# A change to a kernel

A Trainium2 kernel in Tile for eight cores. Each change is traced through the code before it is run; then its result is given, and at the end why.

## The inputs

From the reference program:

~~~python
kernel_name = 'mk_prb_d1_jaxref_r8_1b6516'
~~~

The reference program's inputs, by name, type and shape, before any split over the cores:

~~~text
L0_attn_hidden_states: bfloat16 [8, 256, 256]
L0_attn_W_in: bfloat16 [256, 8512]
L0_attn_conv_w: bfloat16 [4352, 4]
L0_attn_conv_b: bfloat16 [4352]
L0_attn_A: bfloat16 [64]
L0_attn_D: bfloat16 [64]
L0_attn_dt_bias: bfloat16 [64]
L0_attn_norm_w: bfloat16 [4096]
L0_attn_W_out: bfloat16 [4096, 256]
L0_ffn_W1: bfloat16 [6, 1024, 256]
L0_ffn_B1: bfloat16 [6, 1024]
L0_ffn_W2: bfloat16 [6, 256, 1024]
L0_ffn_B2: bfloat16 [6, 256]
L0_ffn_LN_G: bfloat16 [5, 256]
L0_ffn_LN_B: bfloat16 [5, 256]
~~~

## The kernel

This version passes the check below.

~~~python
import numpy as np
import ml_dtypes
import concourse.bass as bass
import concourse.tile as tile
from concourse import mybir
from concourse.replica_groups import PhysicalAddress, get_dma_mask_from_physical, logical_to_physical_core_id
BF = mybir.dt.bfloat16
F32 = mybir.dt.float32
AF = mybir.ActivationFunctionType
OP = mybir.AluOpType
GROUPS = [list(range(8))]
EPS = 1e-5
def input_shard_spec():
    c8 = ("core_a", "core_b", "hbm")
    return {
        "L0_attn_hidden_states": (c8, None, None),
        "L0_ffn_W1": (None, c8, None),
        "L0_ffn_W2": (None, None, c8),
    }
def _consts():
    p = np.arange(128)
    ident = np.eye(128, dtype=np.float32)
    mask = (p[:, None] <= p[None, :]).astype(np.float32)
    neg = np.where(p[:, None] < p[None, :], -1e30, 0.0).astype(np.float32)
    sel = np.zeros((128, 8), np.float32)
    for i in range(128):
        if i % 32 < 24:
            sel[i, i % 8] = -1.0
    return np.concatenate([ident, mask, sel, neg, np.tile(np.eye(32, dtype=np.float32), (4, 1))], axis=1).astype(ml_dtypes.bfloat16)
LAT = 0.12
def _patterns():
    hi = (np.arange(512) % 128 >= 64).astype(np.float32)
    c = np.ones((128, 512), np.float32)
    c[27::32] = -1e30 * hi
    lo = np.broadcast_to((np.arange(256) % 128 < 64).astype(np.float32), (64, 256))
    return c.astype(ml_dtypes.bfloat16), np.ascontiguousarray(lo).astype(ml_dtypes.bfloat16)
class Job:
    __slots__ = ("eng", "cost", "fn", "deps", "alloc", "free", "prio", "aset", "batch", "lat", "end", "start", "n")
    def __init__(self, eng, cost, fn, deps, alloc, free, prio, aset, batch, lat):
        self.eng, self.cost, self.fn, self.deps = eng, cost, fn, [d for d in deps if d is not None]
        self.alloc, self.free, self.prio, self.aset, self.batch, self.lat = alloc, free, prio, aset, batch, lat
        self.end = self.start = None
class Plan:
    def __init__(self, slots):
        self.jobs = []
        self.slots = {k: [0.0] * n for k, n in slots.items()}
        self.left = {}
    def job(self, eng, cost, fn, deps=(), alloc=(), free=(), prio=50, aset=None, batch=None, lat=LAT):
        j = Job(eng, cost, fn, deps, alloc, free, prio, aset, batch, lat)
        j.n = len(self.jobs)
        self.jobs.append(j)
        if batch is not None:
            self.left[batch] = self.left.get(batch, 0) + 1
        return j
    def run(self):
        t_eng = {}
        cur_set, lock, mode = None, None, None
        todo, outs, wait, rdy = [], {}, {}, {}
        for j in self.jobs:
            ds = set(j.deps)
            wait[j] = len(ds)
            for d in ds:
                outs.setdefault(d, []).append(j)
            if not ds:
                todo.append(j)
                rdy[j] = 0.0
        order = []
        while todo:
            best = {}
            for j in todo:
                est = max(t_eng.get(j.eng, 0.0), rdy[j])
                ok = True
                for p in j.alloc:
                    if not self.slots[p]:
                        ok = False
                        break
                    est = max(est, min(self.slots[p]))
                if not ok:
                    continue
                key = est
                if j.eng == "P" and j.aset != mode:
                    key = est + 0.1
                if j.eng == "A":
                    if lock is not None and j.batch != lock and j.aset is not None:
                        continue
                    if j.aset is not None and j.aset != cur_set and j.batch is None:
                        key = est + 1.5
                b = best.get(j.eng)
                now = t_eng.get(j.eng, 0.0)
                k = (max(key, now + 0.15), j.prio, j.n)
                if b is None or k < b[0]:
                    best[j.eng] = (k, est, j)
            assert best, [(j.n, j.eng) for j in todo][:20]
            k, est, j = min(best.values(), key=lambda v: (v[1], v[0]))
            cost = j.cost
            if j.eng == "A" and j.aset is not None and j.aset != cur_set:
                cost += 1.29
                cur_set = j.aset
            if j.eng == "P" and j.aset != mode:
                cost += 0.11
                mode = j.aset
            if j.batch is not None:
                self.left[j.batch] -= 1
                lock = j.batch if self.left[j.batch] else None
            for p in j.alloc:
                self.slots[p].remove(min(self.slots[p]))
            j.start = est
            j.end = est + cost
            t_eng[j.eng] = j.end
            for p in j.free:
                self.slots[p].append(j.end + j.lat)
            todo.remove(j)
            order.append(j)
            for o in outs.get(j, ()):
                wait[o] -= 1
                if not wait[o]:
                    rdy[o] = max([0.0] + [d.end + (d.lat if d.eng != o.eng else 0.02) for d in o.deps])
                    todo.append(o)
        self.finish = max(j.end for j in order)
        for j in order:
            if j.fn is not None:
                j.fn()
        return order
def bc(ap, shape):
    return ap.to_broadcast(shape)
def kernel(tc: tile.TileContext, ins: dict, outs: list) -> None:
    nc = tc.nc
    V, S, G, T = nc.vector, nc.scalar, nc.gpsimd, nc.tensor
    x_in = ins["L0_attn_hidden_states"]
    Wi = ins["L0_attn_W_in"]
    out = outs[0]
    csg_d, ilo_d = (nc.inline_tensor(a, name=n) for a, n in zip(_patterns(), ("csg_d", "ilo_d")))
    cst_d = nc.inline_tensor(_consts(), name="cst_d")
    from contextlib import ExitStack
    es = ExitStack()
    with es:
        P = es.enter_context(tc.tile_pool(name="persist", bufs=1))
        WP = es.enter_context(tc.tile_pool(name="wp", bufs=4))
        R2 = es.enter_context(tc.tile_pool(name="rot", bufs=2))
        H1 = es.enter_context(tc.tile_pool(name="hp", bufs=1))
        DG = es.enter_context(tc.tile_pool(name="dgp", bufs=4))
        U4P = es.enter_context(tc.tile_pool(name="u4p", bufs=2))
        WQ = es.enter_context(tc.tile_pool(name="wqp", bufs=1))
        R3 = es.enter_context(tc.tile_pool(name="rot3", bufs=3))
        DR = es.enter_context(tc.tile_pool(name="dr", bufs=1, space=bass.MemoryType.DRAM))
        BIG = es.enter_context(tc.tile_pool(name="big", bufs=2, space=bass.MemoryType.PSUM))
        MED = es.enter_context(tc.tile_pool(name="med", bufs=2, space=bass.MemoryType.PSUM))
        FF = es.enter_context(tc.tile_pool(name="ff", bufs=2, space=bass.MemoryType.PSUM))
        SSDP = lambda n: 60 + 2 * n
        U4G = (3, 4, 6, 5, 7)
        plan = Plan({"U4": 1, "WQ": 1, "d4": 1, "WP": 4, "BIG": 2, "MED": 2, "FF": 2, "u": 3, "E": 3, "g1": 3, "dg": 4, "M": 2, "h": 1})
        J = plan.job
        pe = lambda cols: cols * 0.52e-3
        def pt(shape, dt, name):
            return P.tile(shape, dt, name=name)
        x0 = pt([128, 2, 256], BF, "x0")
        cst = pt([128, 424], BF, "cst")
        ident = cst[:, 0:128]
        mask = cst[:, 128:256]
        sel = cst[:, 256:264]
        neg = cst[:, 264:392]
        st1 = pt([124, 128], BF, "st1")
        st2 = pt([34, 512], BF, "st2")
        st4 = pt([128, 128], BF, "st4")
        st5 = pt([8, 128], BF, "st5")
        w4 = pt([128, 136], BF, "w4")
        I4 = cst[:, 392:424]
        st3 = pt([10, 128], BF, "st3")
        Ah = pt([64, 1], BF, "Ah")
        dtb = pt([64, 1], BF, "dtb")
        Dbc = pt([128, 64], BF, "Dbc")
        b2 = pt([6, 256], BF, "b2")
        wst = U4P.tile([128, 4, 1040], BF, tag="U4", name="U4")[:].rearrange("p g x -> p (g x)")
        w1s = wst[:, 0:1536].rearrange("p (i d) -> p i d", i=6)
        w2s = wst[:, 1536:3072].rearrange("p (i a h) -> p i a h", i=6, a=2)
        w16 = pt([128, 2, 320], BF, "w16")
        wo = pt([128, 32, 256], BF, "wo")
        ones = pt([128, 1], BF, "ones")
        zt = pt([128, 512], BF, "zt")
        neghalf = pt([128, 1], F32, "neghalf")
        identf = pt([64, 64], F32, "identf")
        xn = pt([128, 2, 256], BF, "xn")
        xnT = pt([128, 2, 256], BF, "xnT")
        pc = pt([128, 134], F32, "pc")
        cw = pt([128, 34, 4], BF, "cw")
        Dc = pt([128, 32], F32, "Dc")
        mine = {}
        wff = [pt([128, 8, 2, 4, 128], BF, f"wff{i}") for i in range(3)]
        dtT = pt([64, 256], F32, "dtT")
        Af = pt([64, 1], F32, "Af")
        csg = pt([128, 2, 256], BF, "csg")
        mov = pt([128, 2, 8, 256], BF, "mov")
        dtt = pt([128, 2, 64], F32, "dtt")
        xT = pt([128, 34, 256], BF, "xT")
        dtx = pt([128, 2, 4096], BF, "dtx")
        cbm = pt([128, 3, 128], BF, "cbm")
        sz = pt([128, 32, 256], BF, "sz")
        fin0 = pt([128, 2, 256], F32, "fin0")
        fin = xn
        csd = DR.tile([8, 4, 8, 256], BF, name="csd")
        yg = sz
        sq = xT
        b1c = pc[:, 0:48]
        cbc = pc[:, 48:82]
        nwc = pc[:, 82:114]
        gc = pc[:, 114:124]
        lbc = pc[:, 124:134]
        SP = nc.sync
        DL = 1.6
        gate = [None]
        def dma(**kw):
            ins_ = SP.dma_start(**kw)
            if gate[0] is not None:
                tc.add_manual_dep(ins_.ins, gate[0].name, mybir.DependencyInfo(
                    mybir.DependencyClass.Sync, mybir.DependencyReason.DATA), reason="send first")
                gate[0] = None
        def load(kb, fn, deps=(), alloc=(), prio=50, eng="SP", n=1):
            return J(eng, max(kb / 330.0, 0.75 * n), fn, deps, alloc, (), prio, lat=DL)
        j_x = load(128, lambda: dma(out=x0[:], in_=x_in[0].rearrange("(a p) d -> p a d", p=128)), prio=0)
        j_cst = load(100, lambda: dma(out=cst[:], in_=cst_d[:, :]), prio=1)
        small = []
        def ld_small():
            q = nc.scalar
            q.dma_start(st2[:], ins["L0_attn_conv_w"][:, :].rearrange("(r p) k -> r (p k)", p=128))
            q.dma_start(st1[48:82, :], ins["L0_attn_conv_b"][:].rearrange("(r p) -> r p", p=128))
            q.dma_start(st1[0:48, :], ins["L0_ffn_B1"][:, :].rearrange("i (r p) -> (i r) p", p=128))
            q.dma_start(st1[82:114, :], ins["L0_attn_norm_w"][:].rearrange("(r p) -> r p", p=128))
            q.dma_start(st1[114:124, :], ins["L0_ffn_LN_G"][:, :].rearrange("i (r p) -> (i r) p", p=128))
            q.dma_start(st3[:], ins["L0_ffn_LN_B"][:, :].rearrange("i (r p) -> (i r) p", p=128))
            q.dma_start(dtb[:], ins["L0_attn_dt_bias"][:].rearrange("(p o) -> p o", o=1))
            q.dma_start(Ah[:], ins["L0_attn_A"][:].rearrange("(p o) -> p o", o=1))
        j_sm = J("A", 0.6, ld_small, prio=0, lat=6.2)
        def ld_w12(j):
            dma(out=w2s[:, 2 * j:2 * j + 2].rearrange("p i a h -> p (i a) h"),
                in_=ins["L0_ffn_W2"][2 * j:2 * j + 2].rearrange("i (a p) h -> p (i a) h", p=128))
            dma(out=w1s[:, 2 * j:2 * j + 2], in_=ins["L0_ffn_W1"][2 * j:2 * j + 2].rearrange("i h d -> h i d"))
        Wv = Wi[:, :].rearrange("(a p) c -> p a c", p=128)
        wc = {}
        def ld_w(c):
            if c == 16:
                t = w16
                n = 320
            else:
                t = WP.tile([128, 2, 512], BF, tag="w", name="w")
                n = 512
            dma(out=t[:], in_=Wv[:, :, c * 512:c * 512 + n])
            wc[c] = t
        j_w = {}
        j_w12 = {}
        chunks = []
        ORD = [0, 2, 1, 3, 4, 6, 5, 7]
        for g in ORD:
            chunks += [8 + g, g]
        def ldw(c, prio):
            j_w[c] = load(264 if c < 16 else 165, lambda: ld_w(c), alloc=["WP"] if c < 16 else [], prio=prio)
        ldw(16, 3)
        j_w12[0] = load(264, lambda: ld_w12(0), prio=2, n=2)
        for k in range(4):
            ldw(chunks[k], 4 + k)
        j_b2 = load(6, lambda: dma(out=b2[:], in_=ins["L0_ffn_B2"][:, :]), prio=9)
        def ld_w4():
            cv = ins["L0_attn_conv_w"][:, :].rearrange("(G c) k -> G (c k)", c=32)
            dma(out=st4[:], in_=cv[0:128])
            dma(out=st5[:], in_=cv[128:136])
        j_st4 = load(40, ld_w4, prio=10, n=2)
        j_w12[1] = load(264, lambda: ld_w12(1), prio=9, n=2)
        for k in range(4, 8):
            ldw(chunks[k], 6 + k)
        j_w12[2] = load(264, lambda: ld_w12(2), prio=15, n=2)
        for k in range(8, 16):
            ldw(chunks[k], 12 + k)
        j_D = load(32, lambda: dma(out=Dbc[:], in_=ins["L0_attn_D"][:].partition_broadcast(128)), prio=17)
        j_wo = []
        for k in range(4):
            def f(k=k):
                dma(out=wo[:, 8 * k:8 * k + 8, :], in_=
                             ins["L0_attn_W_out"][1024 * k:1024 * (k + 1), :].rearrange("(r p) d -> p r d", p=128))
            j_wo.append(load(524, f, prio=40 + k))
        def consts():
            V.memset(ones[:], 1.0)
            V.memset(neghalf[:], -0.5)
            V.memset(zt[:], 0.0)
        j_c0 = J("V", 0.25, consts, prio=0)
        def f_warm():
            wt = BIG.tile([128, 2, 512], F32, tag="big", name="warm")
            for k in range(10):
                T.matmul(wt[:, k % 2, :], zt[:, 0:128], zt[:], start=True, stop=True)
        J("P", 4.3, f_warm, [j_c0], ["BIG"], ["BIG"], prio=0)
        def f_csg():
            dma(out=csg[:], in_=csg_d[:, :].rearrange("p (r t) -> p r t", r=2))
            dma(out=csd[:, 3, :, :], in_=ilo_d[:, :].rearrange("(g e) t -> g e t", g=8))
        j_csg = J("SP", 1.6, f_csg, prio=16)
        j_c1 = J("V", 0.1, lambda: V.tensor_copy(identf[:], cst[0:64, 0:64]), [j_cst], prio=5)
        def ve_of(var_ap, tag, scale):
            ve = R3.tile([128, 1], F32, tag="ve" + tag, name="ve")
            V.tensor_scalar(ve[:], var_ap, scale, EPS, OP.mult, OP.add)
            return ve
        def pow_of(ve, tag):
            rs = R3.tile([128, 1], F32, tag="rs" + tag, name="rs")
            G.tensor_tensor(rs[:], ve[:], neghalf[:], OP.pow)
            return rs
        def layernorm_jobs(src, dst, deps, prio, free=(), src_fn=None):
            box = {}
            def f1():
                s = src()
                st = R3.tile([128, 6], F32, tag="bst", name="bst")
                V.bn_stats(st[:], s)
                ag = R3.tile([128, 2], F32, tag="bag", name="bag")
                V.bn_aggr(ag[:], st[:])
                box["ag"] = ag
                box["ve"] = ve_of(ag[:, 1:2], "l", 1.0)
            def f2():
                box["rs"] = pow_of(box["ve"], "l")
            def f3():
                V.tensor_scalar(dst(), src(), box["ag"][:, 0:1], box["rs"][:], OP.subtract, OP.mult)
            a = J("V", 0.73, f1, deps, prio=prio)
            b = J("G", 0.51, f2, [a], prio=prio)
            return J("V", 0.45, f3, [b], free=free, prio=prio)
        j_xnT = []
        for a in range(2):
            ln = layernorm_jobs(lambda a=a: x0[:, a, :], lambda a=a: xn[:, a, :], [j_x, j_c0], 1)
            box = {}
            def ft(a=a, box=box):
                tp = FF.tile([128, 2, 128], BF, tag="ff", name="tp")
                for d in range(2):
                    T.transpose(tp[:, d, :], xn[:, a, 128 * d:128 * d + 128], ident)
                box["tp"] = tp
            jt = J("P", 0.2, ft, [ln, j_cst], ["FF"], prio=1)
            j_xnT.append(J("V", 0.25, lambda a=a, box=box: V.tensor_copy(xnT[:, :, 128 * a:128 * a + 128], box["tp"][:]),
                           [jt], free=["FF"], prio=1))
        def vecs():
            vp = MED.tile([128, 512], BF, tag="med", name="vp")
            T.transpose(vp[:, 0:124], st1[:, :], ident[0:124, 0:124])
            T.transpose(vp[:, 124:134], st3[:, :], ident[0:10, 0:10])
            st2v = st2[:].rearrange("r (p k) -> r k p", k=4)
            for k in range(4):
                T.transpose(vp[:, 134 + 34 * k:168 + 34 * k], st2v[:, k, :], ident[0:34, 0:34])
            B["vp"] = vp
        B = {}
        j_vp = J("P", 0.4, vecs, [j_sm, j_cst], ["MED"], prio=2)
        def vecs2():
            vp = B["vp"]
            V.tensor_copy(cw[:].rearrange("p r k -> p k r"), vp[:, 134:270].rearrange("p (k r) -> p k r", k=4))
            V.tensor_copy(pc[:], vp[:, 0:134])
        j_pc = J("V", 0.45, vecs2, [j_vp], free=["MED"], prio=2)
        def dcs():
            Dv = Dbc[:].rearrange("p (c two) -> p two c", two=2)
            V.tensor_copy(Dc[0:64, :], Dv[0:64, 0, :])
            V.tensor_copy(Dc[64:128, :], Dv[64:128, 1, :])
        j_dc = J("V", 0.3, dcs, [j_sm, j_D], prio=60)
        cc = es.enter_context(tc.collective(replica_groups=GROUPS, shared_outs=[w[:] for w in wff], sems=3)) if False else None
        j_ff = []
        bcs = {}
        for j in range(3):
            last = None
            cps = []
            for l in range(2):
                box = {}
                def f1(j=j, l=l, box=box):
                    i = 2 * j + l
                    wp = MED.tile([128, 4, 128], BF, tag="med", name="wp")
                    for d in range(2):
                        T.transpose(wp[:, d, :], w1s[:, i, 128 * d:128 * d + 128], ident)
                        T.transpose(wp[:, 2 + d, :], w2s[:, i, d, :], ident)
                    box["wp"] = wp
                def f2(j=j, l=l, box=box):
                    if l == 0:
                        mine[j] = R2.tile([128, 2, 4, 128], BF, tag="mine", name="mine")
                    V.tensor_copy(mine[j][:, l], box["wp"][:])
                jt = J("P", 0.28, f1, [j_w12[j], j_cst], ["MED"], ["U4"] if (j, l) == (2, 1) else (), prio=3)
                cps.append(J("V", 0.35, f2, [jt], free=["MED"], prio=3))
            def ft(j=j):
                if j == 0:
                    B["cc_cm"] = tc.collective(replica_groups=GROUPS, shared_outs=[w[:] for w in wff], sems=3)
                    B["cc"] = B["cc_cm"].__enter__()
                c = B["cc"]
                inc = c.remote_dma_broadcast_einops(
                    wff[j][:].rearrange("p r l k h -> p r (l k h)"),
                    mine[j][:].rearrange("p l k h -> p (l k h)"),
                    remote_sem=c.sems[j], repeat="R p f -> S p R f")
                gate[0] = c.last_trigger.ins if hasattr(c.last_trigger, "ins") else c.last_trigger
                c.wait_inc(c.sems[j], inc, acquire=[wff[j][:]])
                if j == 2:
                    B["cc_cm"].__exit__(None, None, None)
            cuts = (3, 8, 12)
            jt = J("G", 0.2, ft, cps + [j_w[chunks[cuts[j] - 1]]], prio=0)
            j_ff.append(J("SP", 6.2, None, [jt], prio=0, lat=1.2))
            for c in chunks[cuts[j]:]:
                j_w[c].deps.append(j_ff[j])
            if j < 2:
                j_w12[j + 1].deps.append(j_ff[j])
            if j == 0:
                for jj in [j_b2, j_D, j_st4] + j_wo:
                    jj.deps.append(j_ff[0])
        def f_dt():
            dps = MED.tile([64, 256], F32, tag="med", name="dps")
            for a in range(2):
                T.matmul(dps[:], w16[:, a, 256:320], xnT[:, a, :], start=a == 0, stop=a == 1)
            B["dps"] = dps
        j_dt = J("P", pe(512), f_dt, j_xnT + [j_w[16]], ["MED"], prio=4)
        j_sp = J("A", 0.36, lambda: S.activation(dtT[:], B["dps"][:], AF.Softplus, bias=dtb[:]), [j_dt, j_sm],
                 free=["MED"], prio=1, aset="P")
        def f_cs():
            dA = R3.tile([64, 256], F32, tag="g1", name="dA")
            V.tensor_copy(Af[:], Ah[:])
            V.tensor_scalar(dA[:], dtT[:], Af[:], None, OP.mult)
            cs = R3.tile([64, 256], F32, tag="g1", name="cs")
            spl = R3.tile([64, 3, 256], BF, tag="E", name="spl")
            B["spl"] = spl
            V.tensor_tensor_scan(cs[:], bc(ones[0:64, 0:1], [64, 256]), dA[:], 0.0, OP.mult, OP.add)
            r1 = R3.tile([64, 256], F32, tag="g1", name="r1")
            r2 = R3.tile([64, 256], F32, tag="g1", name="r2")
            V.tensor_copy(spl[:, 0, :], cs[:])
            V.tensor_tensor(r1[:], cs[:], spl[:, 0, :], OP.subtract)
            V.tensor_copy(spl[:, 1, :], r1[:])
            V.tensor_tensor(r2[:], r1[:], spl[:, 1, :], OP.subtract)
            V.tensor_copy(spl[:, 2, :], r2[:])
        j_cs = J("V", 2.9, f_cs, [j_sp, j_sm], prio=20)
        def f_csd():
            cv = csd[:].rearrange("(q r) s e t -> q r s e t", r=2)
            for s in range(3):
                dma(out=csd[:, s, :, :], in_=B["spl"][:, s, :])
            for q in range(4):
                dma(out=mov[32 * q + 24:32 * q + 28, :, :, :].rearrange("p r e t -> p r (e t)"),
                    in_=cv[q].rearrange("r s e t -> s r (e t)"))
                dma(out=csg[32 * q:32 * q + 24, :, :], in_=cv[q, :, 0:3].rearrange("r s e t -> (s e) r t"))
        def f_mov(r):
            G.tensor_copy(mov[:, r], bc(sel.unsqueeze(2), [128, 8, 256]))
        j_mv = [J("G", 1.9, lambda r=r: f_mov(r), [j_cst, j_ff[0]] + j_xnT, prio=45) for r in range(2)]
        j_csd = J("SP", 8.2, f_csd, [j_cs, j_csg] + j_mv, prio=30, lat=2.0)
        def f_dtp():
            dtp = MED.tile([128, 2, 64], F32, tag="med", name="dtp")
            for c in range(2):
                T.transpose(dtp[:, c, :], dtT[:, 128 * c:128 * c + 128], identf[:])
            B["dtp"] = dtp
        j_dtp = J("P", 0.5, f_dtp, [j_sp, j_c1], ["MED"], prio=5)
        j_dtt = J("V", 0.25, lambda: V.tensor_copy(dtt[:], B["dtp"][:]), [j_dtp], free=["MED"], prio=5)
        cur = [xnT]
        cur_j = j_xnT
        j_fin0 = []
        FP = 10
        for i in range(6):
            box = {}
            w = wff[i // 2]
            l = i % 2
            gel = []
            for hp in range(4):
                def f1(i=i, hp=hp, box=box, w=w, l=l):
                    if hp == 0:
                        box["cur"] = cur[0]
                        box["h"] = H1.tile([128, 8, 256], BF, tag="h", name="h")
                    ph = FF.tile([128, 2, 256], F32, tag="ff", name="ph")
                    for e in range(2):
                        for d in range(2):
                            T.matmul(ph[:, e, :], w[:, 2 * hp + e, l, d, :], box["cur"][:, d, :], start=d == 0, stop=d == 1)
                    box[hp] = ph
                def f2(i=i, hp=hp, box=box):
                    for e in range(2):
                        rr = 2 * hp + e
                        S.activation(box["h"][:, rr, :], box[hp][:, e, :], AF.Gelu, bias=b1c[:, 8 * i + rr:8 * i + rr + 1])
                jm = J("P", pe(1024), f1, list(cur_j) + [j_ff[i // 2]], ["FF"] + (["h"] if hp == 0 else []), prio=FP)
                gel.append(J("A", 0.72, f2, [jm, j_pc], free=["FF"], prio=FP, aset="G", batch=i))
            nj = []
            for a in range(2):
                bx = {}
                def f3(i=i, a=a, box=box, bx=bx, w=w, l=l):
                    ts = slice(128 * a, 128 * a + 128)
                    if a == 0:
                        cur[0] = R2.tile([128, 2, 256], BF, tag="cur", name="cur") if i < 5 else None
                    box["nxt"] = cur[0]
                    po = FF.tile([128, 256], F32, tag="ff", name="po")
                    T.matmul(po[:], bc(ident[0:6, i:i + 1], [6, 128]), b2[:], start=True, stop=False)
                    for d in range(2):
                        T.matmul(po[:, 128 * d:128 * d + 128], box["cur"][:, d, ts], ident, start=False, stop=False,
                                 skip_group_check=True)
                    for rr in range(8):
                        T.matmul(po[:], box["h"][:, rr, ts], w[:, rr, l, 2:4, :].rearrange("p a b -> p (a b)"),
                                 start=False, stop=rr == 7)
                    bx["po"] = po
                jm = J("P", 1.5, f3, gel + [j_b2], ["FF"], ["h"] if a == 1 else (), prio=FP)
                if i < 5:
                    def fd(bx=bx):
                        if "xh" not in bx:
                            bx["xh"] = R2.tile([128, 256], BF, tag="xh", name="xh")
                        return bx["xh"][:]
                    ln = layernorm_jobs(lambda bx=bx: bx["po"][:], fd, [jm], FP, free=["FF"])
                    def f4(bx=bx):
                        tp = FF.tile([128, 2, 128], BF, tag="ff", name="tp")
                        for d in range(2):
                            T.transpose(tp[:, d, :], bx["xh"][:, 128 * d:128 * d + 128], ident)
                        bx["tp"] = tp
                    def f5(i=i, a=a, bx=bx, box=box):
                        ts = slice(128 * a, 128 * a + 128)
                        for d in range(2):
                            V.tensor_scalar(box["nxt"][:, d, ts], bx["tp"][:, d, :], gc[:, 2 * i + d:2 * i + d + 1],
                                            lbc[:, 2 * i + d:2 * i + d + 1], OP.mult, OP.add)
                    jt = J("P", pe(256), f4, [ln], ["FF"], prio=FP)
                    nj.append(J("V", 0.62, f5, [jt], free=["FF"], prio=FP))
                else:
                    def f6(a=a, bx=bx):
                        V.tensor_tensor(fin0[:, a, :], bx["po"][:], x0[:, a, :], OP.add)
                    j_fin0.append(J("V", 0.35, f6, [jm], free=["FF"], prio=FP))
            cur_j = nj
        def f_w4():
            wp4 = MED.tile([128, 136], BF, tag="med", name="wp4")
            T.transpose(wp4[:, 0:128], B["sp4"][:], ident)
            T.transpose(wp4[:, 128:136], B["sp5"][:], ident[0:8, 0:8])
            B["wp4"] = wp4
        def f_w4p():
            for nm, s, m in (("sp4", st4, 128), ("sp5", st5, 8)):
                B[nm] = P.tile([m, 128], BF, name=nm)
                V.tensor_copy(B[nm][:].rearrange("G (k c) -> G k c", k=4), s[:].rearrange("G (c k) -> G k c", k=4))
        j_w4b = J("V", 0.4, f_w4p, [j_st4], prio=25)
        j_w4a = J("P", 0.2, f_w4, [j_w4b, j_cst], ["MED"], prio=25)
        j_w4 = J("V", 0.2, lambda: V.tensor_copy(w4[:], B["wp4"][:]), [j_w4a], free=["MED"], prio=25)
        def wcol(col, a, n=128):
            c = col // 512
            return wc[c][:, a, col - 512 * c:col - 512 * c + n]
        def conv_group(cts, prio):
            n = len(cts)
            box = {}
            c = 8 + cts[0] // 4
            u4 = cts[0] < 32 and cts[0] // 4 in U4G
            def f1():
                up = BIG.tile([128, 4, 256], F32, tag="big", name="up")
                for e, ct in enumerate(cts):
                    for a in range(2):
                        lw = box["wq"][:, a, 128 * e:128 * e + 128] if u4 else wcol(4096 + 128 * ct, a)
                        T.matmul(up[:, e, :], lw, xnT[:, a, :], start=a == 0, stop=a == 1)
                box["up"] = up
            def f2():
                u = R3.tile([128, 4, 260], BF, tag="u", name="u")
                V.memset(u[:, :, 0:4], 0.0)
                V.tensor_copy(u[:, 0:n, 4:260], box["up"][:, 0:n, :])
                box["u"] = u
            j0 = j_w[c]
            if u4:
                def f0():
                    box["wq"] = WQ.tile([128, 2, 512], BF, tag="wq", name="wq")
                    G.tensor_copy(box["wq"][:].rearrange("p a (e c g) -> p (a e) c g", e=4, g=4),
                                  wc[c][:].rearrange("p a (e g c) -> p (a e) c g", e=4, g=4))
                j0 = J("G", 1.0, f0, [j_w[c]], ["WQ"], ["WP"], prio=prio)
            j1 = J("P", pe(512 * n), f1, j_xnT + [j0], ["BIG"], ["WQ"] if u4 else ["WP"] if c < 16 else (), prio=prio)
            j2 = J("V", 0.1 + 0.27 * n, f2, [j1], ["u"], ["BIG"], prio=prio)
            js, jms = [], []
            if u4:
                gi = cts[0] // 4
                def d1():
                    box["d4"] = WQ.tile([128, 16, 32], BF, tag="d4", name="d4")
                    G.tensor_tensor(box["d4"][:], bc(I4.unsqueeze(1), [128, 16, 32]),
                                    bc(w4[:, 16 * gi:16 * gi + 16].unsqueeze(2), [128, 16, 32]), OP.mult)
                jd = J("G", 1.05, d1, [j_w4], ["d4"], prio=prio)
                jx = []
                for k in range(4):
                    def d2(k=k):
                        if k == 0:
                            box["U"] = U4P.tile([128, 4, 1040], BF, tag="U4", name="U4")
                        dma(out=box["U"][32 * k:32 * k + 32, :, 0:1036],
                            in_=box["u"][:].rearrange("p e t -> p (e t)")[:, k + 1:k + 1037])
                    jx.append(J("SP", 0.82, d2, [j2] + jx[-1:], ["U4"] if k == 0 else (), ["u"] if k == 3 else (), prio=prio, lat=2.0))
                def d3():
                    cp = BIG.tile([128, 4, 256], F32, tag="big", name="cp")
                    for e in range(4):
                        for g in range(4):
                            T.matmul(cp[32 * g:32 * g + 32, e, :], box["d4"][:, 4 * e + g, :],
                                     box["U"][:, g, 260 * e:260 * e + 256], start=True, stop=True)
                    box["cp"] = cp
                jm = J("P", 0.56, d3, [jd] + jx, ["BIG"], ["U4", "d4"], prio=prio - 1, aset="C")
                for e, ct in enumerate(cts):
                    def d4(e=e, ct=ct):
                        S.activation(xT[:, ct, :], box["cp"][:, e, :], AF.Silu, bias=cbc[:, ct:ct + 1])
                    js.append(J("A", 0.36, d4, [jm, j_pc], free=["BIG"] if e == 3 else (), prio=prio, aset="S"))
            for e, ct in () if u4 else enumerate(cts):
                def f3(e=e, ct=ct):
                    dg = DG.tile([128, 4, 128], BF, tag="dg", name="dg")
                    G.tensor_tensor(dg[:], bc(ident.unsqueeze(1), [128, 4, 128]),
                                    bc(cw[:, ct, :].unsqueeze(2), [128, 4, 128]), OP.mult)
                    box["dg", e] = dg
                def f4(e=e, ct=ct):
                    if e == 0:
                        box["cp"] = BIG.tile([128, 4, 256], F32, tag="big", name="cp")
                    for k in range(4):
                        T.matmul(box["cp"][:, e, :], box["dg", e][:, k, :], box["u"][:, e, k + 1:k + 257],
                                 start=k == 0, stop=k == 3)
                def f5(e=e, ct=ct):
                    S.activation(xT[:, ct, :], box["cp"][:, e, :], AF.Silu, bias=cbc[:, ct:ct + 1])
                jd = J("G", 1.0, f3, [j_pc], ["dg"], prio=prio)
                last = e == n - 1
                jm = J("P", pe(1024), f4, [jd, j2] + jms[-1:], ["BIG"] if e == 0 else (), ["dg"] + (["u"] if last else []), prio=prio - 1)
                jms.append(jm)
                js.append(J("A", 0.36, f5, [jm], free=["BIG"] if last else (), prio=prio, aset="S"))
            if cts[0] >= 32:
                return js
            def f6():
                tp = MED.tile([128, 2, 512], BF, tag="med", name="xtp")
                for c_ in range(2):
                    for e, ct in enumerate(cts):
                        T.transpose(tp[:, c_, 128 * e:128 * e + 128], xT[:, ct, 128 * c_:128 * c_ + 128], ident)
                box["tp"] = tp
            def f7():
                c0 = cts[0]
                V.tensor_tensor(
                    dtx[:, :, 128 * c0:128 * c0 + 512].rearrange("p c (h q) -> p c h q", q=64),
                    box["tp"][:].rearrange("p c (h q) -> p c h q", q=64),
                    bc(dtt[:, :, 2 * c0:2 * c0 + 8].unsqueeze(3), [128, 2, 8, 64]), OP.mult)
            jt = J("P", pe(1024), f6, js, ["MED"], prio=prio - 1)
            return J("V", 1.15, f7, [jt, j_dtt], free=["MED"], prio=prio)
        def z_group(zg, prio):
            box = {}
            def f1():
                zp = BIG.tile([128, 4, 256], F32, tag="big", name="zp")
                for e in range(4):
                    for a in range(2):
                        T.matmul(zp[:, e, :], wcol(512 * zg + 128 * e, a), xnT[:, a, :], start=a == 0, stop=a == 1)
                box["zp"] = zp
            def f2():
                S.activation(sz[:, 4 * zg:4 * zg + 4, :], box["zp"][:], AF.Silu)
            j1 = J("P", pe(2048), f1, j_xnT + [j_w[zg]], ["BIG"], ["WP"], prio=prio)
            return J("A", 0.91, f2, [j1], free=["BIG"], prio=prio, aset="S")
        j_bc = conv_group([32, 33], 21)
        def f_cb():
            cbp = MED.tile([128, 3, 128], F32, tag="med", name="cbp")
            BT = xT[:, 32, :]
            CT = xT[:, 33, :]
            for b, (jc, ic) in enumerate([(0, 0), (1, 1), (0, 1)]):
                T.matmul(cbp[:, b, :], BT[:, 128 * jc:128 * jc + 128], CT[:, 128 * ic:128 * ic + 128], start=True, stop=True)
            B["cbp"] = cbp
        def f_cb2():
            cbp = B["cbp"]
            V.tensor_tensor(cbm[:, 0:2, :], cbp[:, 0:2, :], bc(mask.unsqueeze(1), [128, 2, 128]), OP.mult)
            V.tensor_copy(cbm[:, 2, :], cbp[:, 2, :])
        j_cb = J("P", pe(384), f_cb, j_bc, ["MED"], prio=30)
        j_cbm = J("V", 0.55, f_cb2, [j_cb], free=["MED"], prio=30)
        j_cv, j_z = {}, {}
        for k, g in enumerate(ORD):
            j_cv[g] = conv_group([4 * g + e for e in range(4)], 22 + 4 * k)
            j_z[g] = z_group(g, 23 + 4 * k)
        j_nw = []
        for k8 in range(4):
            def f(k8=k8):
                for k in range(8 * k8, 8 * k8 + 8):
                    V.tensor_scalar(wo[:, k, :], wo[:, k, :], nwc[:, k:k + 1], None, OP.mult)
            j_nw.append(J("V", 1.57, f, [j_wo[k8], j_pc], prio=70))
        j_o = []
        acc = {}
        def ssd_unit(r, qp, half, prio):
            Ms = {}
            mj = []
            qs = (2 * qp, 2 * qp + 1)
            for b, (jc, ic) in enumerate([(0, 0), (1, 1), (0, 1)]):
                box = {}
                def f1(b=b, jc=jc, ic=ic, box=box):
                    lp = BIG.tile([128, 2, 512], F32, tag="big", name="lp")
                    K = 28 if b < 2 else 27
                    for qi in range(2):
                        q = 2 * qp + qi
                        T.matmul(lp[:, qi, :], csg[32 * q:32 * q + K, r, 128 * jc:128 * jc + 128],
                                 mov[32 * q:32 * q + K, r, 4 * half:4 * half + 4, 128 * ic:128 * ic + 128],
                                 start=True, stop=b == 2)
                    if b < 2:
                        for qi in range(2):
                            ps = slice(64 * qi, 64 * qi + 64)
                            lv = lp[:, qi, :].rearrange("p (e i) -> p e i", e=4)
                            for jh in range(2):
                                T.matmul(lv[64 * jh:64 * jh + 64, :, 64 * jh:64 * jh + 64], neg[ps, 64 * qi:64 * qi + 64],
                                         bc(ident[ps, 64 * qi:64 * qi + 64].unsqueeze(1), [64, 4, 64]),
                                         start=False, stop=True)
                    box["lp"] = lp
                def f2(b=b, box=box):
                    E = R3.tile([128, 8, 128], BF, tag="E", name="E")
                    S.activation(E[:], box["lp"][:].rearrange("p q (e i) -> p (q e) i", e=4), AF.Exp)
                    box["E"] = E
                def f3(b=b, box=box):
                    M = R2.tile([128, 8, 128], BF, tag=f"M{b}", name="M")
                    V.tensor_tensor(M[:], box["E"][:], bc(cbm[:, b, :].unsqueeze(1), [128, 8, 128]), OP.mult)
                    Ms[b] = M
                j1 = J("P", (0.25 if b < 2 else 0) + 0.27, f1, [j_csd], ["BIG"], prio=prio - 1, aset="L")
                j2 = J("A", 0.91, f2, [j1], ["E"], ["BIG"], prio=prio, aset="E")
                mj.append(J("V", 0.6, f3, [j2, j_cbm], ["M"] if b == 0 else (), ["E"], prio=prio))
            for qi in range(2):
                c0 = 8 * qs[qi] + 4 * r + 2 * half
                box = {}
                def f4(qi=qi, c0=c0, box=box):
                    yp = MED.tile([128, 2, 256], F32, tag="med", name="yp")
                    for ci in range(2):
                        for (b, jc, ic, st, sp) in ((0, 0, 0, True, True), (2, 0, 1, True, False), (1, 1, 1, False, True)):
                            for hh in range(2):
                                hd = 2 * (c0 + ci) + hh
                                T.matmul(yp[64 * hh:64 * hh + 64, ci, 128 * ic:128 * ic + 128],
                                         dtx[:, jc, 64 * hd:64 * hd + 64],
                                         Ms[b][:, 4 * qi + 2 * ci + hh, :], start=st, stop=sp)
                    box["yp"] = yp
                def f5(c0=c0, box=box):
                    g1 = R3.tile([128, 2, 256], BF, tag="g1", name="g1")
                    for ci in range(2):
                        V.scalar_tensor_tensor(g1[:, ci, :], xT[:, c0 + ci, :], Dc[:, c0 + ci:c0 + ci + 1],
                                               box["yp"][:, ci, :], OP.mult, OP.add)
                    V.tensor_tensor(yg[:, c0:c0 + 2, :], g1[:], sz[:, c0:c0 + 2, :], OP.mult)
                def f6(c0=c0):
                    G.tensor_tensor(sq[:, c0:c0 + 2, :], yg[:, c0:c0 + 2, :], yg[:, c0:c0 + 2, :], OP.mult)
                def f7(c0=c0):
                    first = "op0" not in acc
                    if first:
                        for a in range(2):
                            t = FF.tile([128, 512], F32, tag="ff", name=f"op{a}")
                            acc[f"op{a}"] = t
                            T.matmul(t[:, 0:257], zt[:, 0:128], zt[:, 0:257], start=True, stop=False)
                    for k in (c0, c0 + 1):
                        for a in range(2):
                            ts = slice(128 * a, 128 * a + 128)
                            T.matmul(acc[f"op{a}"][:, 0:256], yg[:, k, ts], wo[:, k, :], start=False, stop=False,
                                     skip_group_check=True)
                def f8(c0=c0):
                    for k in (c0, c0 + 1):
                        for a in range(2):
                            T.matmul(acc[f"op{a}"][:, 256:257], sq[:, k, 128 * a:128 * a + 128], ones[:],
                                     start=False, stop=False, skip_group_check=True)
                g0 = c0 // 4
                j4 = J("P", pe(768), f4, mj + [j_cv[g0]], ["MED"], ["M"] if qi == 1 else (), prio=prio - 1, aset="Y")
                j5 = J("V", 1.25, f5, [j4, j_z[g0], j_dc], free=["MED"], prio=prio)
                j6 = J("G", 1.11, f6, [j5], prio=prio)
                j7 = J("P", pe(1024), f7, [j5, j_nw[c0 // 8]] + j_fin0 + j_o[:1], ["FF", "FF"] if not j_o else (), prio=prio + 20)
                j_o.append(j7)
                j_sq.append(J("P", 0.12, f8, [j6, j_o[0]], prio=prio + 21))
        j_sq = []
        n = 0
        for qp in range(2):
            for r in range(2):
                for half in range(2):
                    ssd_unit(r, qp, half, SSDP(n))
                    n += 1
        rs_ = {}
        def f_ss():
            for a in range(2):
                T.matmul(acc[f"op{a}"][:, 0:257], zt[:, 0:128], zt[:, 0:257], start=False, stop=True)
        j_ss = J("P", 0.3, f_ss, j_sq + j_o, prio=90)
        j_f = []
        for a in range(2):
            def f1(a=a):
                rs_["ve", a] = ve_of(acc[f"op{a}"][:, 256:257], "o", 1.0 / 4096)
            def f2(a=a):
                rs_[a] = pow_of(rs_["ve", a], "o")
            def f3(a=a):
                V.scalar_tensor_tensor(fin[:, a, :], acc[f"op{a}"][:, 0:256], rs_[a][:], fin0[:, a, :], OP.mult, OP.add)
            j1 = J("V", 0.07, f1, [j_ss])
            j2 = J("G", 0.5, f2, [j1])
            j_f.append(J("V", 0.4, f3, [j2] + j_o + j_fin0))
        every = wff[0][:].rearrange("p r l k h -> p (r l k h)")[:, 0:4096].rearrange("p (r f) -> p r f", r=8)
        def f_out():
            with tc.collective(replica_groups=GROUPS, shared_outs=[every], sems=1) as cc:
                (recv,) = cc.sems
                for arm in tc.SwitchCoreId([mybir.EngineType.Pool], n=128):
                    rank = arm.logical % 8
                    if rank == 0:
                        cc.wait_entry_barrier(synchronizes=[every])
                        G.tensor_copy(every[:, 0, :], fin[:].rearrange("p a d -> p (a d)"))
                        n = sum(get_dma_mask_from_physical(logical_to_physical_core_id(arm.logical + k), arm.pa.phys).bit_count()
                                for k in range(1, 8))
                        cc.wait_inc(recv, n, acquire=[every])
                    else:
                        dst = logical_to_physical_core_id(arm.logical - rank)
                        pa = PhysicalAddress.from_phys(dst, node_id=arm.node_id_4)
                        cc.remote_dma(every[:, rank, :], fin[:].rearrange("p a d -> p (a d)"), remote_sem=recv,
                                      pid=pa.pnc, routing_id=pa.rid,
                                      dma_engine_mask=get_dma_mask_from_physical(arm.pa.phys, dst))
        J("G", 5.0, f_out, j_f)
        ET = mybir.EngineType
        with tc.manual_schedule(engines={ET.PE, ET.Activation, ET.DVE, ET.SP, ET.Pool}):
            order = plan.run()
        nc.sync.dma_start(out.rearrange("r (a p) d -> p r a d", p=128),
                          every.rearrange("p r (a d) -> p r a d", a=2))
~~~

## The check

Each version is built for the chip and then run in the instruction-level simulator with its race detector on. The run must end, and the outputs must be finite and agree with the reference within bounds. A version can fail by a data race, a semaphore race, a deadlock, NaN or inf, wrong values, a read of memory that it has not written, or a refusal by the build. The simulator fills memory that was never written with NaN and refuses most reads of bytes that still belong to an earlier tile. Tile gives a tile its slot at its first write; tiles of one tag take their slots in the order in which the code first writes them, while other ready work may be reordered; a deadlock over slots is found when the kernel is built.

## Change 1, to the kernel above

~~~diff
--- before.py
+++ after.py
@@ -64,6 +64,15 @@
             if not ds:
                 todo.append(j)
                 rdy[j] = 0.0
+        bl = {}
+        import sys
+        sys.setrecursionlimit(10000)
+        def lev(j):
+            if j not in bl:
+                bl[j] = j.cost + max([0.0] + [lev(o) + (j.lat if o.eng != j.eng else 0.0) for o in outs.get(j, ())])
+            return bl[j]
+        for j in self.jobs:
+            lev(j)
         order = []
         while todo:
             best = {}
@@ -87,7 +96,7 @@
                         key = est + 1.5
                 b = best.get(j.eng)
                 now = t_eng.get(j.eng, 0.0)
-                k = (max(key, now + 0.15), j.prio, j.n)
+                k = (max(key, now + 0.15), -bl[j] if j.eng in "VA" else j.prio, j.n)
                 if b is None or k < b[0]:
                     best[j.eng] = (k, est, j)
             assert best, [(j.n, j.eng) for j in todo][:20]
~~~

### Trace

1. Hunk 1: after the ready list is set up, `lev` computes for each job its cost plus the longest chain behind it, into `bl`, and the recursion limit is raised. No tile or semaphore is touched. Hunk 2: in the sort key `k`, jobs on V and A use `-bl[j]` in place of `j.prio`; P, G and SP keep `j.prio`. The emitted order per engine can change, and with it the first-write order of tags u, E, M0, M1, M2, g1 and others.

2. Is the Python sound? `outs` is filled by the loop above, `outs.get(j, ())` covers leaves, and costs and lats are floats. Keys compared within one engine have one form; across engines they are floats, with `j.n` ending ties. The graph has a few hundred jobs, below 10000. This closes.

3. Does any job read data whose producer is not in its deps? `f_cs` follows `j_sp`; conv `f5` reaches `j_pc` through `jd`; SSD `f3` lists `j_cbm`; `f5` lists `j_z[g0]` and `j_dc`; `f7` lists `j_nw` and `j_fin0`. `sq` aliases `xT`, but `f6` follows `j5`, `j4` and `j_cv[g0]`, which closes the transposes that read `xT`. `spl` uses tag E without a plan slot, yet every E tile follows `j_csd`, which read it. In `f3` of the FFN, a=0 and a=1 run on P with the old key, so `cur[0]` is set in time. No early read is found.

4. Do the plan's slots describe the real pools under any order? M: `["M"] if b == 0 else ()`. Tags `f"M{b}"` in R2 give two buffers each to M0, M1 and M2, but the plan charges only b=0. The b=1 and b=2 multiplies carry no slot check and no dep on the b=0 multiply. Where b=0 of unit n finds `self.slots["M"]` empty, the planner does `continue` on that job and may still emit b=1 of unit n. That is then a third M1 tile while units n-2 and n-1 hold both buffers. Its write must wait for the last reader of unit n-2, matmul `f4` with qi=1.

5. What held this back before the change? The SSD priorities are 60, 62, 64 and so on, from `SSDP(n)`. On V, `f5` of unit 0 had 60 and `f3` of unit 3 had 66, so with both ready the older `f5` went first. Also, z Silus had 23 to 51 on A and beat the exps on that term.

6. New values: `f3` costs 0.6, then 0.12, then `f4` at 0.40, 0.12 and `f5` at 1.25 with its tail. So `bl[f3]` exceeds `bl[f5]` by about 1.24. Units are nearly equal in tail, apart from the unit holding `j_o[0]`. The exp likewise exceeds the z Silu, whose next job is `f5`. Among jobs startable within 0.15, V now takes any later unit's `f3` before an older unit's `f5`.

7. Trips. Units 0 and 1 take both M slots. `f4(0,0)` and `f4(0,1)` take both MED slots; M of unit 0 is freed and unit 2 takes it. `f4(1,0)` needs MED, which only `f5(0,0)` or `f5(0,1)` frees. `f3(3,b0)` finds M empty, and holds one E of three. The exp for (3,b1) gets another E, so `f3(3,b1)` is startable. V now chooses between `f5(0,0)` and `f3(3,b1)`: the latter wins.

8. Is V loaded enough for the two to compete? Per unit V has 3×0.6 + 2×1.25 = 4.3, while A has 3×0.91 = 2.73. V falls behind A, so both kinds queue there; a z Silu still pending makes `f5` later yet.

9. The resulting wait: on V, `f3(3,b1)` stands ahead of `f5(0,0)` and needs the M1 buffer of unit 1. That is released by `f4(1,1)` on P. `f4(1,1)` needs a MED bank, released by an `f5(0,·)` behind the blocked instruction on V. The Trainium skill's page on TensorE states that VectorE's queue is strict FIFO, so nothing overtakes. `tc.manual_schedule(engines={...ET.DVE...})` appears to keep the emitted order; its body is not printed.

10. Middle and last units: the same shape recurs with n-2, n-1 and n up to unit 7, so one occurrence suffices. BIG and u could also jam the planner at `assert best`, but P keeps its priorities and no such state is traced.

11. Weighing: data order is covered by deps, and Tile orders the accesses, so races and wrong values are unlikely. The uncharged M1 and M2 tiles, with `f3` now preferred to `f5`, close a cycle through M, MED and the V queue. The exact planned times cannot be fully summed by hand, so a lucky order remains possible. The forecast is a deadlock over slots, found when the kernel is built.

Verdict before the run: it deadlocks (chance of passing: 25 in 100).

### Result

The version deadlocked.

~~~text
concourse.bass_interp.DeadlockException: Deadlock detected!
Tile M_1843 (needed by I-1844, InstTensorTensor from kernel.py::684) is waiting for a slot of tag 'M1' of pool 'rot' (bufs=2); all of that tag's slots are held by M_1752, M_1791.
Tile yp_1898 (needed by I-1899, InstMatmult from kernel.py::698) is waiting for a slot of tag 'med' of pool 'med' (bufs=2); all of that tag's slots are held by yp_1794, yp_1846.
If the tiles on a line above must be live at the same time, raise bufs= for their tag or give some of them another tag.
Core 0, ins I-1860, InstTensorTensor from kernel.py::684 deadlocked waiting for instruction I-1844, InstTensorTensor from kernel.py::684 to start in instruction I-1860
Core 0, ins I-1874, InstTensorScalarPtr from kernel.py::705 deadlocked waiting for instruction I-1860, InstTensorTensor from kernel.py::684 to start in instruction I-1874
Core 0, ins I-1875, InstTensorScalarPtr from kernel.py::705 deadlocked waiting for instruction I-1874, InstTensorScalarPtr from kernel.py::705 to start in instruction I-1875
Core 0, ins I-1876, InstTensorTensor from kernel.py::707 deadlocked waiting for instruction I-1874, InstTensorScalarPtr from kernel.py::705 to complete in instruction I-1876
Core 0, ins I-1876, InstTensorTensor from kernel.py::707 deadlocked waiting for instruction I-1875, InstTensorScalarPtr from kernel.py::705 to complete in instruction I-1876
Core 0, ins I-1894, InstTensorScalarPtr from kernel.py::705 deadlocked waiting for instruction I-1874, InstTensorScalarPtr from kernel.py::705 to start in instruction I-1894
Core 0, ins I-1894, InstTensorScalarPtr from kernel.py::705 deadlocked waiting for instruction I-1876, InstTensorTensor from kernel.py::707 to start in instruction I-1894
Core 0, ins I-1896, InstTensorTensor from /opt
~~~

## Trying a fix

Steps 4 and 9 found it. `M_1843` of tag `M1` is wanted by `I-1844` while `M_1752` and `M_1791` hold both buffers. `yp_1898` waits behind `yp_1794` and `yp_1846`, whose likely reader `I-1874` queues behind `I-1844`. Each M tag needs its own charge in the plan.

~~~diff
--- before.py
+++ after.py
@@ -158,5 +158,5 @@
         SSDP = lambda n: 60 + 2 * n
         U4G = (3, 4, 6, 5, 7)
-        plan = Plan({"U4": 1, "WQ": 1, "d4": 1, "WP": 4, "BIG": 2, "MED": 2, "FF": 2, "u": 3, "E": 3, "g1": 3, "dg": 4, "M": 2, "h": 1})
+        plan = Plan({"U4": 1, "WQ": 1, "d4": 1, "WP": 4, "BIG": 2, "MED": 2, "FF": 2, "u": 3, "E": 3, "g1": 3, "dg": 4, "M0": 2, "M1": 2, "M2": 2, "h": 1})
         J = plan.job
         pe = lambda cols: cols * 0.52e-3
@@ -686,5 +686,5 @@
                 j1 = J("P", (0.25 if b < 2 else 0) + 0.27, f1, [j_csd], ["BIG"], prio=prio - 1, aset="L")
                 j2 = J("A", 0.91, f2, [j1], ["E"], ["BIG"], prio=prio, aset="E")
-                mj.append(J("V", 0.6, f3, [j2, j_cbm], ["M"] if b == 0 else (), ["E"], prio=prio))
+                mj.append(J("V", 0.6, f3, [j2, j_cbm], [f"M{b}"], ["E"], prio=prio))
             for qi in range(2):
                 c0 = 8 * qs[qi] + 4 * r + 2 * half
@@ -726,5 +726,5 @@
                                      start=False, stop=False, skip_group_check=True)
                 g0 = c0 // 4
-                j4 = J("P", pe(768), f4, mj + [j_cv[g0]], ["MED"], ["M"] if qi == 1 else (), prio=prio - 1, aset="Y")
+                j4 = J("P", pe(768), f4, mj + [j_cv[g0]], ["MED"], ["M0", "M1", "M2"] if qi == 1 else (), prio=prio - 1, aset="Y")
                 j5 = J("V", 1.25, f5, [j4, j_z[g0], j_dc], free=["MED"], prio=prio)
                 j6 = J("G", 1.11, f6, [j5], prio=prio)
~~~

Each mask multiply now needs a planned buffer of its own tag, two per tag as in `R2`, so a third M1 write is emitted only after an older unit's `f4`. No memory is added. The new risk is a planner jam at `assert best`: three E tiles and two BIG tiles can wait on M while a convolution or z group needs BIG. The early weight loads and the P priorities make that less likely than a pass. Chance of passing: 75 in 100.

The patched version passed the check.

The pass shows that every wait on the M tags is met in the one order that the patched plan emitted; the patched version was not run on a chip. The patch cures the fault and keeps the `-bl[j]` ranking. It gives up emitting `f3` for b=1 or b=2 before a buffer is planned free. The three edits were run only together. Another place to mend: `if qi == 1` frees M although that `f4` does not depend on the one with qi=0.

## Why change 1 failed

Rule (code and message): a new tile of a full tag waits for the last use of an older one, and VectorE keeps its emitted order. So a rotating tag that the plan neither charges nor holds back by a dependency can deadlock the build when its writer is emitted, on its in-order engine, ahead of the job that lets an old tile go. Before the change, `j.prio` from `SSDP`, 60 + 2n, put an older unit's `f5` before a later unit's `f3`, which protected the uncharged tags.

On a chip. The build stops while the instructions are being ordered, so no program exists and nothing reaches a chip.

The trace in hindsight. One clause is false: step 6 sets apart the tail of the unit holding `j_o[0]`. Behind every `f5` the longest chain runs through `f6` and `f8`, 0.12 + 1.11 + 0.12 + 0.12 = 1.47 before `f_ss`. The way through `j_o[0]` and another `f7` adds only 0.12 + 0.53 + 0.53 = 1.18, so all units have the same tail. The forecast does not rest on that clause.

Steps 4, 6 and 9 decided it: the uncharged tag, the 1.24 advantage of `f3` over `f5`, and the circle. The message shows the two waits for slots and VectorE's order; the missing charge, the 1.24, `f4` as the reader of the M tiles and `f5` as the reader of the `yp` tiles come from the code.

Step 9 left open whether `tc.manual_schedule` keeps the emitted order; the "to start" lines settle that it does for these instructions. Step 11's doubt about a lucky order is settled too. Steps 7 and 8 chose units 0, 1 and 3 by estimated load; the message does not name units, so which unit jams first remains unconfirmed. Step 10's possible jam at `assert best` did not come first, and it did not appear in the patched version either, although that one charges more slots.

To carry over. When a change re-ranks jobs in a hand-written plan with in-order engines, check every rotating tag the plan does not charge. Ask whether a new tile's writer can now be queued ahead of the job that lets an old tile be released.
